# A change to a kernel

A Trainium2 kernel in Tile. Each change is traced through the code before it is run; then its result is given, and at the end why.

## The inputs

From the reference program:

~~~python
kernel_name = 'mk_conv_seq_d2_conv_nhwc256_1bb9ec'
~~~

The reference program's inputs, by name, type and shape:

~~~text
x: float32 [4, 64, 64, 256]
L0_conv_Wq: float32 [256, 32]
L0_conv_bq: float32 [32]
L0_conv_Wk: float32 [256, 32]
L0_conv_bk: float32 [32]
L0_conv_Wv: float32 [256, 256]
L0_conv_bv: float32 [256]
L0_conv_gamma: float32 []
L1_conv_w_perc: float32 [768, 1, 3, 3]
L1_conv_b_perc: float32 [768]
L1_conv_w_up1: float32 [512, 768, 1, 1]
L1_conv_b_up1: float32 [512]
L1_conv_w_up2: float32 [256, 512, 1, 1]
L1_conv_b_up2: float32 [256]
L1_conv_w_qkv: float32 [768, 256]
L1_conv_b_qkv: float32 [768]
~~~

## The kernel

This version passes the check below. Parts that the changes do not touch are left out, as marked.

~~~python
from contextlib import ExitStack
from itertools import chain
import concourse.bass as bass
import concourse.tile as tile
from concourse import mybir
from concourse.masks import make_identity
from concourse._compat import with_exitstack
F32 = mybir.dt.float32
AF = mybir.ActivationFunctionType
ALU = mybir.AluOpType
AX = mybir.AxisListType
PSUM = bass.MemoryType.PSUM
P = 128
B, H, W, C = 4, 64, 64, 256
N = H * W
CQK = C // 8
CH = C // P
HP, WP = H + 2, W + 2
NB = 512
RB = NB // W
NBLK = N // NB
NT = N // P
TPB = NB // P
TAPS = 9
KR, KW = 4, W // 2
HALO = KR // 2
QR, QW = KR + 2, KW + 1
UP = KR // 2 + 1
MULT = 3
NPC = MULT * CH
HID = 2 * C
NHC = HID // P
NEG = -1.0e30
GRP = P // CQK
NG = NT // GRP
# ... lines 36 to 41 stand in the diff
def attention_then_perception_kernel(
    ctx: ExitStack,
    tc: tile.TileContext,
# ... lines 45 to 48 left out
    b_v: bass.AP,
# ... lines 50 to 60 left out
):
    nc = tc.nc
    const = ctx.enter_context(tc.tile_pool(name="const", bufs=1))
    def loaded(src, name, shape=None, queue=None):
        t = const.tile(list(shape or src.shape), F32, tag=name, name=name)
        (queue or nc.sync).dma_start(out=t, in_=src)
        return t
# ... lines 68 to 70 left out
    def unshifted():
        fctx = ExitStack()
        pool = fctx.enter_context(tc.tile_pool(name="fast", bufs=1))
# ... lines 74 to 76 left out
        def tile_of(shape, tag, name, bufs=1):
            return pool.tile(shape, F32, tag=tag, name=name, bufs=bufs)
        def bank(tag, name):
            return psum.tile([P, NB], F32, tag=tag, name=name, bufs=2)
        turns = ["m"]
# ... lines 82 to 93 stand in the diff
        wv = loaded(w_v, "wv", queue=nc.scalar)
# ... lines 95 to 101 stand in the diff
                out=bqk2[r * CQK : (r + 1) * CQK, :], in_=b_qk[:, r % 2 : r % 2 + 1]
            )
        renew(2)
        renew(3)
        nc.gpsimd.memset(ones, 1.0)
# ... lines 107 to 113 stand in the diff
            m = near[r * KW : (r + 1) * KW]
            for half in range(2):
                for sign in (1, -1):
# ... lines 117 to 124 left out
        ident = tile_of([P, NB], "lsum", "ident")[:, :P]
# ... lines 126 to 128 left out
        for q in range(0, P, SQ):
            part = fold[q : q + SQ].rearrange("p (j r) -> p j r", r=SQ)
            nc.gpsimd.affine_select(
                out=part, in_=part, compare_op=ALU.not_equal, fill=1.0,
                base=0, pattern=[[0, P // SQ], [-1, SQ]], channel_multiplier=1,
            )
        def watch(values):
            n = values.free_size()
            for i in range(0, n, C):
                at = watched[:, : min(C, n - i)]
                nc.gpsimd.tensor_tensor(at, at, values[:, i : min(n, i + C)], ALU.add)
        queries, keys, values, staged = {}, {}, {}, {}
        packed = tc.dram_tile([CQK, B * N], F32, name="packed")
        def fetch(s):
            b, g = divmod(s, NBLK)
            if 2 <= s < NBLK:
                if s == 2:
                    both = tile_of([P, NHC, NB], "hid", "xc_2_3")
                    staged[2], staged[3] = both[:, :CH], both[:, CH:]
                elif s == NBLK - 1:
                    t = tile_of([P, CH, UP + RB, W], "lq", f"xc_{s}")
                    staged[s] = t[:, :, UP:, :].rearrange("p c h w -> p c (h w)")
                elif s > 3:
                    t = tile_of([P, CH, 2, HALO + RB, KW], "h", f"xc_{s}", 3)
                    staged[s] = t.rearrange("p c a h w -> p (c a h w)")[:, : CH * NB].rearrange(
                        "p (c n) -> p c n", c=CH
                    )
# ... lines 156 to 170 stand in the diff
                for r in range(2):
                    nc.tensor.matmul(
                        ps[2 * r * CQK : 2 * (r + 1) * CQK, :],
# ... lines 174 to 176 left out
            st = tile_of([P, NB], "st", f"st_{s}")
            nc.scalar.activation(st, ps, AF.Identity, bias=bqk2)
            if s == 0:
                queries[0] = tile_of([P, NB], "qa", "qa_0", 2)
                for j in range(GRP):
                    nc.sync.dma_start(
                        out=queries[0][j * CQK : (j + 1) * CQK, :], in_=st[:CQK, :]
# ... lines 184 to 190 stand in the diff
                        out=keys[s + r][j * CQK : (j + 1) * CQK, :],
                        in_=st[at + CQK : at + 2 * CQK, bass.ts(j, P)],
                    )
                if s + r:
                    nc.sync.dma_start(
                        out=packed[:, bass.ts(s + r, NB)], in_=st[at : at + CQK, :]
                    )
        def project_v(s, pair, tag="m"):
            xc = staged[s]
            if pair == 0:
                values[s] = tile_of([P, TPB, C], "v", f"v_{s}", NBLK + 1)
            ps = bank(tag, f"v_{s}_{pair}")
            for i in range(2):
                for kin in range(CH):
                    nc.tensor.matmul(
                        ps[:, i * C : (i + 1) * C],
# ... lines 207 to 217 stand in the diff
            return [lambda: project_v(s, 0), lambda: project_v(s, 1)] + pair
        def spread_queries(s):
            queries[s] = tile_of([P, NB], "qa", f"qa_{s}", 2)
            for j in range(GRP):
                nc.sync.dma_start(
                    out=queries[s][j * CQK : (j + 1) * CQK, :],
                    in_=packed[:, bass.ts(s, NB)],
                )
        energies, weights, sums, accs, lsums, lrdens = {}, {}, {}, {}, {}, {}
        parts_, inverses, turneds = {}, {}, {}
        DIRECT = NSLOT - LAG_HID - 1
        def energy(s, G):
            e = epsum.tile([P, GRP, NB], F32, tag="e", name=f"e_{s}_{G}", bufs=1)
            key = keys[s - s % NBLK + G]
            for j in range(GRP):
                rows = slice(j * CQK, (j + 1) * CQK)
                nc.tensor.matmul(
                    e[:, j, :], lhsT=key[rows, :], rhs=queries[s][rows, :],
# ... lines 236 to 238 left out
        def weight(s, G, half):
            p = tile_of([P, 2, NB], "p", f"p_{s}_{G}_{half}", 3)
# ... lines 241 to 255 left out
        def add_up(s, G, half):
            p = weights[s, G, half]
            if G == 0 and half == 0:
                sums[s] = tile_of([P, 2, NB], "den", f"den_{s}")
                nc.vector.tensor_copy(sums[s], p)
                return
            den = sums[s]
            nc.vector.tensor_tensor(den, den, p, ALU.add)
            if G == NG - 1 and half == 1:
                nc.vector.tensor_tensor(den[:, 0, :], den[:, 0, :], den[:, 1, :], ALU.add)
# ... lines 266 to 270 left out
        def partial_sums(s):
            a = shared(s)
            parts_[s] = tile_of([P, 2, NJ], "parts", f"parts_{s}")
            turneds[s] = tile_of([P, CH, NB], "xc", f"turned_{s}", 2)
            todo = [sums[s][:, 0, :]] + ([] if a is None else [lsums.pop(a)])
            for i, t in enumerate(todo):
                nc.vector.transpose(turneds[s][:, i, :], t)
                nc.vector.tensor_reduce(
                    parts_[s][:, i, :], squares(turneds[s][:, i, :]), axis=AX.X, op=ALU.add
                )
            watch(parts_[s][:, : len(todo), :].rearrange("p i j -> p (i j)"))
        def on_all(values, turned, out):
            nc.vector.tensor_copy(
                squares(turned), values.unsqueeze(2).to_broadcast([P, NJ, SQ])
# ... lines 285 to 291 stand in the diff
            given = parts_.pop(s).rearrange("p i j -> p (i j)")[:, :n]
            nc.tensor.matmul(ps, lhsT=fold, rhs=given, start=True, stop=True)
# ... lines 294 to 304 stand in the diff
                    nc.vector.scalar_tensor_tensor(
# ... lines 306 to 348 stand in the diff
                        acc, win, AF.Identity, bias=bperc[:, half, j : j + 1], scale=wt
# ... lines 350 to 372 stand in the diff
            ps = job_bank(f"hid_{s}_{d}")
            for i in range(NPC):
                nc.tensor.matmul(
                    ps, lhsT=wup1[:, i, bass.ts(d, P)], rhs=percs[s][i],
                    start=(i == 0), stop=(i == NPC - 1),
                )
            nc.scalar.activation(hids[s][:, d, :], ps, AF.Gelu, bias=bup1[:, d : d + 1])
        def below(s):
            hs[s] = tile_of([P, CH, 2, HALO + RB, KW], "h", f"h_{s}", 3)
            if s == 0:
                nc.vector.memset(hs[s][:, :, :, :HALO, :], 0.0)
            else:
                nc.scalar.copy(hs[s][:, :, :, :HALO, :], hs[s - 1][:, :, :, RB:, :])
            if s == NSLOT:
                nc.vector.memset(hs[s][:, :, :, HALO : 2 * HALO, :], 0.0)
# ... lines 388 to 394 stand in the diff
            for d in range(NHC):
                nc.tensor.matmul(
                    ps, lhsT=wup2[:, d, bass.ts(c, P)], rhs=hids[s][:, d, :],
                    start=(d == 0), stop=(d == NHC - 1),
                )
            for half in range(2):
                cols = slice(half * KW, (half + 1) * KW)
                nc.vector.scalar_tensor_tensor(
# ... lines 403 to 409 stand in the diff
        wg = pool.tile([P, CH, C], F32, tag="wg", name="wg")
        small = pool.tile([P, 2 * CH + 1], F32, tag="small", name="small")
# ... lines 412 to 424 stand in the diff
                        nc.tensor.transpose(
                            ps[:, d * C + kin * P : d * C + (kin + 1) * P],
                            w[:, kin, bass.ts(d, P)], ident,
                        )
                nc.vector.tensor_copy(t, ps.rearrange("p (d c) -> p d c", c=C))
                turned.append(t)
                yield
            wq, wk = turned
            ps = job_bank("wg")
            for kin in range(CH):
                for d in range(CH):
                    nc.tensor.matmul(
                        ps[:, kin * C : (kin + 1) * C],
                        lhsT=wq[:, d, bass.ts(kin, P)], rhs=wk[:, d, :],
# ... lines 439 to 441 left out
            yield
            ps = job_bank("small")
            nc.vector.memset(small, 0.0)
            bq, bk = blqk[:, :CH], blqk[:, CH:]
            for at, (w, b) in enumerate(((wk, bq), (wq, bk))):
                for i in range(CH):
                    for d in range(CH):
                        nc.tensor.matmul(
                            ps[:, 2 * at + i : 2 * at + i + 1],
                            lhsT=w[:, d, bass.ts(i, P)], rhs=b[:, d : d + 1],
# ... lines 452 to 461 left out
        def guide(s, i):
# ... lines 463 to 473 left out
            nc.scalar.activation(
                guides[0][:, i, UP:, :].rearrange("p h w -> p (h w)"), ps, AF.Identity,
                bias=bg[:, i : i + 1],
# ... lines 477 to 483 left out
        def border(s):
# ... lines 485 to 487 left out
            parts = [
# ... lines 489 to 491 left out
            if row is not None:
                parts.append((slice(n_side, n_side + W), lambda h: h[:, row]))
            for to, of in parts:
                for kin in range(CH):
                    nc.tensor.matmul(
                        ps[0:1, to], lhsT=wc[:, kin : kin + 1], rhs=of(pixels(s, kin)),
                        start=(kin == 0), stop=(kin == CH - 1),
                    )
            n = parts[-1][0].stop
            one = pad[0:1, :]
            nc.scalar.activation(one[:, :n], ps[0:1, :n], AF.Exp, bias=bc, scale=-(C**-0.5))
            nc.gpsimd.tensor_scalar(one[:, :n], one[:, :n], 3.0, None, ALU.mult)
            if row is not None:
                ends = one[:, n_side : n : W - 1]
                nc.gpsimd.tensor_scalar(ends, ends, 2.0 / 3.0, None, ALU.mult)
        def keys_of(s, t, half, kin):
            return hs[s][:, kin, half, t * KR : (t + 1) * KR, :].rearrange("p h w -> p (h w)")
        def local_values(s, t):
            ps = job_bank(f"lv_{s}_{t}")
# ... lines 511 to 516 left out
                    )
            for half in range(2):
                if s < NSLOT - 2:
# ... lines 520 to 526 stand in the diff
                if s >= NSLOT - 1:
                    square = tile_of([P, 2, NB], "den", f"lv_{s}_{t}_{half}_2")[:, 0, :C]
                    nc.gpsimd.tensor_tensor(square, lv, lv, ALU.mult)
                    watch(square)
        def pieces(s):
            return (
                ((s, 0), slice(0, 3), slice(3, 6)),
                ((s, 1), slice(1, 7), slice(0, 6)),
                ((s + 1, 0), slice(5, 8), slice(0, 3)),
            )
        def columns(half):
            return slice(half * (KW - 1), half * (KW - 1) + QW)
        def scores(s, half):
            g = s % NBLK
            ps = job_bank(f"s_{s}_{half}")
            tiles, rows, top = (2, QR, 0) if s < NSLOT else (1, UP, RB)
            n = tiles * rows * QW
            for t in range(tiles):
                for kin in range(CH):
                    nc.tensor.matmul(
                        ps[:, t * QR * QW : t * QR * QW + rows * QW].rearrange(
# ... lines 548 to 550 left out
                        rhs=guides[0][:, kin, top + t * KR : top + t * KR + rows, columns(half)],
                        start=(kin == 0), stop=(kin == CH - 1),
                    )
            if s < NSLOT - 2:
# ... lines 555 to 561 stand in the diff
                if s == NSLOT:
                    p = late[s][:, half * C : half * C + QR * QW]
            near_ws[s, half] = p.rearrange("p (t h w) -> p t h w", h=QR, w=QW)
            nc.scalar.activation(p[:, :n], ps[:, :n], AF.Exp, scale=C**-0.5)
            engine = nc.vector if s >= NSLOT - 2 else nc.gpsimd
            pv = p[:, :n].rearrange("p (t n) -> p t n", t=tiles)
            mask = near[:, half, :rows, :].rearrange("p h w -> p (h w)")
            engine.tensor_tensor(
                pv, pv, mask.unsqueeze(1).to_broadcast([P, tiles, rows * QW]), ALU.mult
            )
            if g == 0:
                nc.gpsimd.memset(p[P // 2 :, : UP * QW], 0.0)
                if s < NSLOT:
# ... lines 575 to 577 left out
        def local_sum(s):
            t = tile_of([P, NB], "lsum", f"lsum_{s}")
            tv = t.rearrange("p (h w) -> p h w", w=W)
            nc.gpsimd.memset(t, 0.0)
            for half in range(2):
                for (block, t_), rows, of in pieces(s):
                    to = tv[:, rows, columns(half)]
                    nc.gpsimd.tensor_tensor(to, to, near_ws[block, half][:, t_, of, :], ALU.add)
            one = t[0:1, :].rearrange("p (h w) -> p h w", w=W)
            edge = one[:, :, 0 : W : W - 1]
            nc.gpsimd.tensor_tensor(edge, edge, pad_side[0:1], ALU.add)
            row = edge_row(s)
            if row is not None:
                nc.gpsimd.tensor_tensor(one[:, row, :], one[:, row, :], pad_line[0:1], ALU.add)
            lsums[s] = t
        def local_total(s):
            ps = bank("acc", f"ld_{s}") if s >= DIRECT else job_bank(f"ld_{s}")
            totals[s] = ps
            if s < DIRECT:
                nc.tensor.matmul(ps, lhsT=ones, rhs=lsums.pop(s), start=True, stop=True)
                return
            pv = ps.rearrange("p (h w) -> p h w", w=W)
            todo = [
                (pv[:, rows, columns(half)], near_ws[block, half][:, t, of, :])
                for half in range(2) for (block, t), rows, of in pieces(s)
            ]
            todo.append((pv[:, :, 0 : W : W - 1], pad_side))
            if edge_row(s) is not None:
                todo.append((pv[:, edge_row(s), :], pad_line))
            for i, (to, p) in enumerate(todo):
                nc.tensor.matmul(
                    to, lhsT=ones, rhs=p, start=(i == 0), stop=(i == len(todo) - 1),
                    skip_group_check=True,
                )
        def local_reciprocal(s):
            inverse = tile_of([P, 2, NJ], "inverse", f"linverse_{s}")[:, 0, :]
# ... lines 614 to 620 stand in the diff
            b, g = divmod(s, NBLK)
            ps = job_bank(f"lo_{s}_{c}")
            pv = ps.rearrange("p (h w) -> p h w", w=W)
            todo = [(half, *piece) for half in range(2) for piece in pieces(s)]
            for i, (half, (block, t), rows, of) in enumerate(todo):
                nc.tensor.matmul(
                    pv[:, rows, columns(half)],
                    lhsT=lvs[block, t, half][:, bass.ts(c, P)],
# ... lines 629 to 635 stand in the diff
            engine, res = nc.gpsimd, o
            if s >= DIRECT and s != NSLOT - 2:
                if c == 0:
                    results[s] = tile_of([P, CH, NB], "xc", f"res_{s}", 2)
                engine, res = nc.vector, results[s][:, c, :]
            ov, rv = (t.rearrange("p (h a w) -> p h a w", a=2, w=KW) for t in (o, res))
            engine.tensor_tensor(rv, ov, pixels(s, c), ALU.add)
            nc.sync.dma_start(out=out[b, :, c, bass.ts(g, NB)], in_=res)
        def job(f, s, *args, n=NSLOT):
            return [lambda: f(s, *args)] if 0 <= s < n else []
        fetch(0)
        fetch(1)
# ... lines 648 to 655 stand in the diff
            project_v(1, i)
        project_qk(2)
        energy(0, 0)
        weight(0, 0, 0)
        weight(0, 0, 1)
# ... lines 661 to 666 stand in the diff
            fetch(s)
            fetch(s + 1)
            project_qk(s)
        early_jobs = [lambda: early(4), *projections(3), lambda: early(6)]
        early_jobs += [*projections(4)[:2], *projections(5), *projections(6)[:2], *projections(7)]
# ... lines 672 to 687 stand in the diff
            nxt = []
            if g == NBLK - 1 and b + 1 < B:
                nxt = [projections(slot + 1 + i) for i in range(NBLK)]
                for i in range(2):
# ... lines 692 to 711 stand in the diff
                ]
                conv = chain(conv, perceive(slot - 1, upper))
                n_steps += NPC * (TAPS - 1 + 3)
            for point in range(points):
                G, half = divmod(point, 2)
                after = slot + (G + 1) // NG, (G + 1) % NG
                if half == 0:
                    if G == NG // 2 and slot + 1 < NSLOT:
                        spread_queries(slot + 1)
                    if G == NG // 2:
                        for do in job(border, k - 1):
                            do()
                    if after[0] < NSLOT:
                        energy(*after)
                if after[0] < NSLOT:
                    weight(*after, half)
                for do in jobs[point]:
                    do()
                product(slot, G, half)
                if point == 0:
                    add_up(slot, 0, 0)
                if point < points - 1:
# ... lines 734 to 740 stand in the diff
                    next(combine)
                    blqk = loaded(b_lqk, "blqk")
                    wperc = loaded(w_perc, "wperc")
                    bperc = loaded(b_perc, "bperc")
# ... lines 745 to 750 stand in the diff
                if nxt and half == 1:
                    for do in nxt[G]:
                        do()
                    if slot and G + 2 < NBLK:
                        fetch(slot + 1 + G + 2)
            for _ in conv:
                pass
            if slot < NSLOT - 1:
                next(finish(slot))
# ... lines 760 to 764 left out
        last = NSLOT - 1
        conv = perceive(last, whole)
        def run(*jobs):
            for f, s, *args, steps in jobs:
                f(s, *args)
                for _ in range(steps):
                    next(conv, None)
        finishing = finish(last, ((0, 1), (1, RB)))
        next(finishing)
        run((guide, last - 2, 0, 0), (guide, last - 2, 1, 0))
        for _ in perceive(last - 1, lower):
            pass
        next(finishing)
        run(
            (scores, last - 2, 0, 0), (scores, last - 2, 1, 0),
            (hidden, last - 1, 0, 6), (hidden, last - 1, 1, 6), (hidden, last - 1, 2, 6),
            (local_total, last - 3, 0), (border, last - 2, 0), (hidden, last - 1, 3, 6),
            (update, last - 1, 0, 4), (update, last - 1, 1, 4), (local_values, last - 1, 0, 2),
            (guide, last - 1, 0, 2), (local_values, last - 1, 1, 2), (guide, last - 1, 1, 2),
            (scores, last - 1, 0, 2), (scores, last - 1, 1, 2), (local_total, last - 2, 0),
            (border, last - 1, 0),
        )
        for _ in conv:
            pass
        next(finishing)
        run(
            (hidden, last, 0, 0), (local_reciprocal, last - 3, 0), (hidden, last, 1, 0),
            (local_product, last - 3, 0, 0), (local_product, last - 3, 1, 0),
            (local_reciprocal, last - 2, 0), (hidden, last, 2, 0),
            (local_product, last - 2, 0, 0), (hidden, last, 3, 0), (local_product, last - 2, 1, 0),
            (update, last, 0, 0), (update, last, 1, 0), (below, NSLOT, 0),
            (local_values, last, 0, 0), (guide, last, 0, 0), (local_values, last, 1, 0),
            (guide, last, 1, 0), (local_values, NSLOT, 0, 0),
            (scores, last, 0, 0), (scores, last, 1, 0), (local_total, last - 1, 0),
            (local_reciprocal, last - 1, 0), (border, last, 0), (scores, NSLOT, 0, 0),
            (scores, NSLOT, 1, 0), (local_product, last - 1, 0, 0),
            (local_product, last - 1, 1, 0), (local_total, last, 0), (local_reciprocal, last, 0),
            (local_product, last, 0, 0), (local_product, last, 1, 0),
        )
        good = tile_of([P, 3], "good", "good")
        nc.vector.tensor_reduce(good[:, 0:1], watched, axis=AX.X, op=ALU.add)
        nc.vector.tensor_scalar(good[:, 1:2], good[:, 0:1], -WATCH_MAX, None, ALU.is_ge)
        nc.vector.scalar_tensor_tensor(
            good[:, 2:3], good[:, 0:1], WATCH_MAX, good[:, 1:2], ALU.is_le, ALU.mult
        )
        ps = bank("m", "good_sum")
# ... lines 811 to 817 stand in the diff
        xpool = sctx.enter_context(tc.tile_pool(name="x", bufs=2))
        ps_acc = sctx.enter_context(tc.tile_pool(name="ps_acc", bufs=4, space=PSUM))
# ... lines 820 to 823 left out
        def load_x(b):
            t = xpool.tile([P, CH, HP * WP], F32, tag="xp", name=f"xps_{b}")
            nc.sync.dma_start(out=t, in_=x[b])
# ... lines 827 to 832 stand in the diff
        nc.scalar.dma_start(out=bqk, in_=b_qk)
        ident = own.tile([P, P], F32, tag="ident", name="ident")
        make_identity(nc, ident)
        zrow = own.tile([P, WP], F32, tag="zrow", name="zrow")
        nc.gpsimd.memset(zrow, 0.0)
        mask = own.tile([P, 4, WP], F32, tag="mask", name="mask")
        nc.gpsimd.memset(mask, 0.0)
        for half in range(2):
            m = mask[half * W : (half + 1) * W]
            nc.gpsimd.affine_select(
                out=m, in_=m, compare_op=ALU.is_ge, fill=NEG,
                base=0, pattern=[[0, 4], [1, WP]], channel_multiplier=-1,
            )
            nc.gpsimd.affine_select(
                out=m, in_=m, compare_op=ALU.is_ge, fill=NEG,
                base=2, pattern=[[0, 4], [-1, WP]], channel_multiplier=1,
            )
            nc.gpsimd.memset(m[:, half, :], NEG)
        def layer0_shifted(b, xp, pool, ppool):
            xv = xp.rearrange("p c (h w) -> p c h w", w=WP)
            def tokens(kin, row, rows):
                return xv[:, kin, 1 + row : 1 + row + rows, 1 : 1 + W]
            qa = pool.tile([CQK + 1, N], F32, tag="qa", name=f"qas_{b}")
            ka = pool.tile([CQK + 1, N], F32, tag="ka", name=f"kas_{b}")
            v = pool.tile([P, NT, C], F32, tag="v", name=f"vs_{b}")
            nc.gpsimd.memset(ka[CQK : CQK + 1, :], 1.0)
            for g in range(NBLK):
                cols = bass.ts(g, NB)
                xc = ppool.tile([P, CH, NB], F32, tag="xc", name=f"xcs_{b}_{g}", bufs=2)
# ... lines 862 to 916 left out
            for g in range(NBLK):
# ... lines 918 to 942 left out
                rden = ppool.tile([P, NB], F32, tag="rden", name=f"rdens_{b}_{g}", bufs=1)
                nc.vector.reciprocal(rden, dps)
                for c in range(CH):
# ... lines 946 to 949 left out
                    dst = tokens(c, g * RB, RB)
# ... lines 951 to 953 left out
        def layer1_shifted(b, xp, pool):
            xv = xp.rearrange("p c (h w) -> p c h w", w=WP)
            hs, qs, ks, vbs, vas = {}, {}, {}, {}, {}
            def pointwise(k):
                perc = pool.tile([P, NPC, NB], F32, tag="perc", name=f"percs_{b}_{k}", bufs=2)
                for i in range(NPC):
                    half, j = divmod(i, MULT)
                    acc = perc[:, i, :].rearrange("p (h w) -> p h w", w=W)
                    for tap in range(TAPS):
                        dy, dx = divmod(tap, 3)
                        win = xv[:, half, k * RB + dy : k * RB + dy + RB, dx : dx + W]
# ... lines 965 to 973 left out
                hid = pool.tile([P, NHC, NB], F32, tag="hid", name=f"hids_{b}_{k}", bufs=2)
# ... lines 975 to 998 left out
            def project(k):
# ... lines 1000 to 1004 left out
                for i in range(2 * CH):
# ... lines 1006 to 1011 left out
                    if i < CH:
                        dst, src = q[:, i, :], ps
                    else:
                        dst = kk[:, i - CH, :, 1 : 1 + W]
# ... lines 1016 to 1049 left out
            def local_attention(k):
                va, vb, q = outer_values(k), vbs[k], qs[k]
                oT = [bank(ps_acc, "acc", f"oTs_{b}_{k}_{c}") for c in range(CH)]
                for t in range(TPB):
                    r = k * RB + 2 * t
                    s = bank(ps_m, "m", f"ss_{b}_{k}_{t}")
                    for slot, row, rows in ((0, r + 2, 1), (1, r - 1, 1), (2, r, 2)):
                        dst = s[:, slot * WP : (slot + rows) * WP]
                        lhsT = q[:, :, bass.ts(t, P)]
                        if not 0 <= row < H:
                            nc.tensor.matmul(
                                dst, lhsT=lhsT[:, 0, :], rhs=zrow, start=True, stop=True
                            )
                            continue
                        blk, at = divmod(row, RB)
                        for kin in range(CH):
                            nc.tensor.matmul(
                                dst, lhsT=lhsT[:, kin, :],
# ... lines 1068 to 1082 left out
                    rden = pool.tile([P, 1], F32, tag="rd1", name=f"rd1s_{b}_{k}_{t}", bufs=2)
# ... lines 1084 to 1094 left out
                    nc.scalar.copy(pTs.rearrange("p u n -> p (u n)"), pT[:, : 2 * P])
                    for c in range(CH):
                        for u, vals in ((0, va), (1, vb)):
                            nc.tensor.matmul(
                                oT[c][:, bass.ts(t, P)],
                                lhsT=vals[:, t, bass.ts(c, P)], rhs=pTs[:, u, :],
# ... lines 1101 to 1103 left out
                for c in range(CH):
                    nc.vector.tensor_tensor(o[:, c, :], oT[c], hs[k][:, c, :], ALU.add)
                nc.sync.dma_start(out=out[b, :, :, bass.ts(k, NB)], in_=o)
            for k in range(NBLK + 1):
                if k < NBLK:
# ... lines 1109 to 1113 left out
        for b in range(B):
            xp = xp_next
# ... lines 1116 to 1119 left out
            ) as ppool:
                layer0_shifted(b, xp, pool, ppool)
            with tc.tile_pool(name=f"l1_{b}", bufs=2) as pool:
# ... lines 1123 to 1129 stand in the diff
    import numpy as np
    import concourse.bacc as bacc
    from concourse.bass_utils import run_bass_kernel_spmd as run
# ... lines 1133 to 1135 left out
    xp = np.zeros((B, P, CH, HP, WP), a["x"].dtype)
    xp[:, :, :, 1 : 1 + H, 1 : 1 + W] = a["x"].reshape(B, H, W, CH, P).transpose(0, 4, 3, 1, 2)
    b_qkv = a["L1_conv_b_qkv"]
    laid = {
        "x": xp.reshape(B, P, CH, HP * WP),
# ... lines 1141 to 1143 left out
        "b_v": a["L0_conv_bv"].reshape(1, C),
        "gamma": a["L0_conv_gamma"].reshape(1, 1),
        "w_perc": a["L1_conv_w_perc"].reshape(CH, P, MULT, TAPS).transpose(1, 0, 2, 3),
        "b_perc": a["L1_conv_b_perc"].reshape(CH, P, MULT).transpose(1, 0, 2),
        "w_up1": a["L1_conv_w_up1"].reshape(HID, CH, P, MULT).transpose(2, 1, 3, 0).reshape(P, NPC, HID),
# ... lines 1149 to 1163 left out
    args.append(nc.dram_tensor("out_0", (B, P, CH, N), F32, kind="ExternalOutput").ap())
# ... lines 1165 to 1169 left out
~~~

## The check

Each version is built for the chip and then run in the instruction-level simulator with its race detector on. The run must end, and the outputs must be finite and agree with the reference within bounds. A version can fail by a data race, a semaphore race, a deadlock, NaN or inf, wrong values, a read of memory that it has not written, or a refusal by the build. The simulator fills memory that was never written with NaN and refuses most reads of bytes that still belong to an earlier tile. Tile gives a tile its slot at its first write; tiles of one tag take their slots in the order in which the code first writes them, while other ready work may be reordered; a deadlock over slots is found when the kernel is built. The race detector takes semaphore waits and drains, with what follows from them, as order. Queue order serves between TensorE's matmuls and transposes, except in the row-tile case below; on another engine it does not order a compute instruction's write after an earlier compute instruction's read, whatever the distance. It also counts as data races, when nothing orders them, two engines on one PSUM bank and 32-partition quadrant, reads included; two matmuls from different row tiles of one tiling mode into one bank and quadrant; and two Pool instructions in which different Q7 cores both read or both write the same 16 partitions, the cores being counted from each operand's start partition. A wait on an engine's compute instruction covers its earlier compute instructions. Most reads of SBUF or PSUM bytes last written under another tensor's name are refused, padding included.

## Change 1, to the kernel above

~~~diff
--- before.py
+++ after.py
@@ -36,6 +36,7 @@
 SQ = 32
 NJ = NB // SQ
 NSLOT = B * NBLK
+RING = 4
 WATCH_MAX = 1.0e22
 LAG_PERC, LAG_HID, LAG_ATT = 2, 3, 5
 @with_exitstack
@@ -82,12 +83,15 @@
         def job_bank(name):
             turns.append(turns.pop(0))
             return bank("m", name) if turns[-1] == "m" else turns[-1](name)
-        xp = pool.tile([P, CH, HP * WP], F32, tag="xp", name="xp")
+        RP = RING * RB + 2
+        xp = pool.tile([P, CH, RP * WP], F32, tag="xp", name="xp")
         xv = xp.rearrange("p c (h w) -> p c h w", w=WP)
+        def ring(slot):
+            return 1 + slot % RING * RB
         def renew(slot, cs=slice(0, CH)):
             b, g = divmod(slot, NBLK)
-            at = slice((1 + g * RB) * WP, (1 + (g + 1) * RB) * WP)
-            nc.sync.dma_start(out=xp[:, cs, at], in_=x[b, :, cs, at])
+            to, of = (slice(r * WP, (r + RB) * WP) for r in (ring(slot), 1 + g * RB))
+            nc.sync.dma_start(out=xp[:, cs, to], in_=x[b, :, cs, of])
         wqk = pool.tile([P, CH, 2, CQK], F32, tag="wqk", name="wqk")
         nc.scalar.dma_start(out=wqk, in_=w_qk)
         renew(0, slice(0, 1))
@@ -95,7 +99,6 @@
         renew(0, slice(1, 2))
         renew(1, slice(0, 1))
         renew(1, slice(1, 2))
-        bv = loaded(b_v.partition_broadcast(P), "bv", [P, C], nc.scalar)
         bqk2 = pool.tile([P, 1], F32, tag="bqk2", name="bqk2")
         for r in range(4):
             nc.scalar.dma_start(
@@ -107,7 +110,7 @@
         nc.gpsimd.memset(watched, 0.0)
         for c in range(CH):
             nc.gpsimd.memset(xp[:, c, 0:WP], 0.0)
-            nc.gpsimd.memset(xp[:, c, (HP - 1) * WP :], 0.0)
+            nc.gpsimd.memset(xp[:, c, (RP - 1) * WP :], 0.0)
         near = pool.tile([P, 2, QR, QW], F32, tag="near", name="near")
         nc.gpsimd.memset(near, 1.0)
         for r in range(KR):
@@ -156,15 +159,15 @@
             else:
                 staged[s] = tile_of([P, CH, NB], "xc", f"xc_{s}", 2)
             rows = x[b].rearrange("p c (h w) -> p c h w", w=WP)
-            at = slice(1 + g * RB, 1 + (g + 1) * RB)
+            at, of = (slice(r, r + RB) for r in (1 + g * RB, ring(s)))
             for c in range(CH):
                 to = staged[s][:, c, :].rearrange("p (h w) -> p h w", w=W)
-                if b > 0:
+                if s >= RING:
                     nc.sync.dma_start(out=to, in_=rows[:, c, at, 1 : 1 + W])
                 elif c == 0:
-                    nc.vector.tensor_copy(to, xv[:, c, at, 1 : 1 + W])
+                    nc.vector.tensor_copy(to, xv[:, c, of, 1 : 1 + W])
                 else:
-                    nc.scalar.copy(to, xv[:, c, at, 1 : 1 + W])
+                    nc.scalar.copy(to, xv[:, c, of, 1 : 1 + W])
         def project_qk(s):
             ps = bank("m", f"qk_{s}")
             for kin in range(CH):
@@ -184,7 +187,7 @@
                     )
             for r in range(2):
                 at = 2 * r * CQK
-                keys[s + r] = tile_of([P, P], "ka", f"ka_{s + r}", NBLK + 2)
+                keys[s + r] = tile_of([P, P], "ka", f"ka_{s + r}", NBLK + 1)
                 queue = nc.sync if s + r else nc.scalar
                 for j in range(GRP):
                     queue.dma_start(
@@ -207,11 +210,8 @@
                         lhsT=xc[:, kin, bass.ts(2 * pair + i, P)], rhs=wv[:, kin, :],
                         start=(kin == 0), stop=(kin == CH - 1),
                     )
-            nc.vector.tensor_tensor(
-                values[s][:, 2 * pair : 2 * pair + 2, :],
-                ps.rearrange("p (t c) -> p t c", c=C),
-                bv.unsqueeze(1).to_broadcast([P, 2, C]),
-                ALU.add,
+            nc.scalar.copy(
+                values[s][:, 2 * pair : 2 * pair + 2, :], ps.rearrange("p (t c) -> p t c", c=C)
             )
         def projections(s):
             pair = [lambda: project_qk(s)] if s % 2 == 0 else []
@@ -285,7 +285,6 @@
             )
             nc.vector.transpose(out, turned)
         def finish(s, parts=((0, RB),)):
-            g = s % NBLK
             acc = accs.pop(s)
             n = NJ * (1 if shared(s) is None else 2)
             ps = bank("m", f"dps_{s}")[:, :n]
@@ -294,11 +293,10 @@
             inverse = tile_of([P, 2, NJ], "inverse", f"inverse_{s}")
             inverses[s] = inverse
             nc.vector.reciprocal(inverse.rearrange("p i j -> p (i j)")[:, :n], ps)
-            rden = tile_of([P, NB], "rden", f"rden_{s}", 2)
+            rden = sums.pop(s)[:, 1, :]
             on_all(inverse[:, 0, :], turneds[s][:, 0, :], rden)
             watch(inverse.rearrange("p i j -> p (i j)")[:, :n])
-            sums.pop(s)
-            os = [tile_of([P, NB], "o", f"o_{s}_{c}", 3) for c in range(CH)]
+            os = [tile_of([P, NB], "o", f"o_{s}_{c}", 2) for c in range(CH)]
             for r0, r1 in parts:
                 n = slice(r0 * W, r1 * W)
                 for c, o in enumerate(os):
@@ -306,43 +304,68 @@
                         o[:, n], acc[c][:, n], gam[:, 0:1], rden[:, n], ALU.mult, ALU.mult
                     )
                 for c, o in enumerate(os):
-                    dst = xv[:, c, 1 + g * RB + r0 : 1 + g * RB + r1, 1 : 1 + W]
-                    nc.vector.tensor_tensor(
-                        dst, o[:, n].rearrange("p (h w) -> p h w", w=W), dst, ALU.add
+                    dst = xv[:, c, ring(s) + r0 : ring(s) + r1, 1 : 1 + W]
+                    nc.vector.scalar_tensor_tensor(
+                        dst, o[:, n].rearrange("p (h w) -> p h w", w=W), gbv[:, c : c + 1], dst,
+                        ALU.add, ALU.add,
                     )
                 if len(parts) > 1:
                     yield
+            if s < NSLOT - 1:
+                rim(s)
             for o in os:
                 watch(o)
             yield
+        def rim(s):
+            g = s % NBLK
+            if g == RING - 1:
+                nc.scalar.copy(xv[:, :, 0, :], xv[:, :, RP - 2, :])
+            elif g == NBLK - 1:
+                nc.gpsimd.memset(xv[:, :, 0, :], 0.0)
+            if g == RING:
+                nc.scalar.copy(xv[:, :, RP - 1, :], xv[:, :, 1, :])
+            elif (g == 0 and s > 0) or s == NSLOT - 2:
+                nc.gpsimd.memset(xv[:, :, RP - 1, :], 0.0)
         def local_denominator(s):
             at = s + LAG_ATT - 1
-            lrdens[s] = tile_of([P, NB], "rden", f"lrden_{s}", 2)
+            lrdens[s] = tile_of([P, NB], "rden", f"lrden_{s}")
             on_all(inverses[at][:, 1, :], turneds[at][:, 1, :], lrdens[s])
-        percs, hids, hs = {}, {}, {}
-        NPERC = NPC + 3
+        percs, mixes, hids, hs = {}, {}, {}, {}
+        NPERC = MULT + 1
+        LOWER, MIX3, UPPER, UPPER2, MIX1, MIX2, MIX4 = range(7)
+        def perc_tile(name):
+            return tile_of([P, 7, C], "perc", name, NPERC)
+        thirds = []
+        def late_tile(name):
+            if not thirds:
+                t = perc_tile(name).rearrange("p s n -> p (s n)")
+                thirds[:] = [t[:, i * NB : (i + 1) * NB] for i in range(3)]
+            return thirds.pop(0)
         def spare(name):
             return tile_of([P, TPB, C], "v", name, NBLK + 1).rearrange(
                 "p (a t) c -> p a (t c)", a=2
             )
-        def perceive(s, parts):
-            g = s % NBLK
-            ahead = s >= NSLOT - LAG_PERC
+        def perceive(s, steps):
+            at = ring(s) - 1
             percs.setdefault(s, {})
             def begin(i):
-                if not ahead:
-                    perc = tile_of([P, NB], "perc", f"perc_{s}_{i}", NPERC)
-                else:
+                if s >= NSLOT - LAG_PERC:
                     if i % 2 == 0:
                         percs[s, i] = spare(f"perc_{s}_{i}")
-                    perc = percs[s, i - i % 2][:, i % 2, :]
-                percs[s][i] = perc
+                    percs[s][i] = percs[s, i - i % 2][:, i % 2, :]
+                else:
+                    upper, j = divmod(i, MULT)
+                    if not upper:
+                        mixes[s, j] = perc_tile(f"perc_{s}_{j}")
+                    percs[s][i] = mixes[s, j][:, 2 * upper : 2 * upper + 2, :].rearrange(
+                        "p s n -> p (s n)"
+                    )
                 tap_of(i, 0, 0, RB)
             def tap_of(i, tap, r0, r1):
                 half, j = divmod(i, MULT)
                 dy, dx = divmod(tap, 3)
                 acc = percs[s][i].rearrange("p (h w) -> p h w", w=W)[:, r0:r1, :]
-                win = xv[:, half, g * RB + dy + r0 : g * RB + dy + r1, dx : dx + W]
+                win = xv[:, half, at + dy + r0 : at + dy + r1, dx : dx + W]
                 wt = wperc[:, half, j, tap : tap + 1]
                 if tap == 0:
                     nc.scalar.activation(
@@ -350,23 +373,78 @@
                     )
                 else:
                     nc.vector.scalar_tensor_tensor(acc, win, wt, acc, ALU.mult, ALU.add)
-            for i, taps, r0, r1 in parts:
-                if taps[0] == 0:
-                    if i not in percs[s]:
-                        begin(i)
-                    if ahead and i + 1 < NPC:
-                        begin(i + 1)
-                for tap in taps:
-                    if tap > 0:
-                        tap_of(i, tap, r0, r1)
-                        yield
-        whole = [(i, range(TAPS), 0, RB) for i in range(NPC)]
+            for i, tap, *rows in steps:
+                if tap is None:
+                    t = mixes[s, i]
+                    to, a, b, op = rows
+                    nc.vector.tensor_tensor(t[:, to, :], t[:, a, :], t[:, b, :], op)
+                    yield
+                elif tap > 0:
+                    tap_of(i, tap, *rows)
+                    yield
+                elif i not in percs[s]:
+                    begin(i)
+        def by_turns(outputs, taps, r0, r1):
+            return [(i, tap, r0, r1) for tap in taps for i in outputs]
+        MIXED = (
+            (MIX1, MIX3, UPPER2, ALU.add), (MIX3, LOWER, MIX3, ALU.subtract),
+            (MIX2, MIX1, LOWER, ALU.subtract), (MIX4, UPPER, MIX2, ALU.subtract),
+        )
+        mixed = [
+            step for j in range(MULT)
+            for step in by_turns((j, j + MULT), range(TAPS), 0, RB) + [(j, None, *m) for m in MIXED]
+        ]
+        pairs = [(i, i + 1) for i in range(0, NPC, 2)]
+        whole = [step for p in pairs for step in by_turns(p, range(TAPS), 0, RB)]
         LOW = TAPS - 3
         upper = [
-            part for i in range(NPC)
-            for part in ((i, range(LOW), 0, RB), (i, range(LOW, TAPS), 0, RB - 1))
+            step for p in pairs
+            for step in by_turns(p, range(LOW), 0, RB) + by_turns(p, range(LOW, TAPS), 0, RB - 1)
         ]
-        lower = [(i, range(LOW, TAPS), RB - 1, RB) for i in range(NPC)]
+        lower = by_turns(range(NPC), range(LOW, TAPS), RB - 1, RB)
+        wmix = pool.tile([P, 4, MULT, C], F32, tag="wmix", name="wmix")
+        def mix_weights():
+            y = [[wup1[:, i * MULT : (i + 1) * MULT, bass.ts(j, C)] for j in range(2)] for i in range(2)]
+            for to, a, b in (
+                (0, y[0][1], y[0][0]), (1, y[1][1], wmix[:, 0]), (2, y[1][1], y[0][1]),
+                (3, y[1][0], wmix[:, 1]),
+            ):
+                nc.gpsimd.tensor_tensor(wmix[:, to], a, b, ALU.subtract)
+        def hidden_part(s, d, part):
+            if d == 0 and part == 0:
+                hids[s] = tile_of([P, NHC, NB], "hid", f"hid_{s}")
+            q = hids[s].rearrange("p d (a n) -> p (d a) n", a=2)
+            q11, q21, q12, q22 = 2 * d, 2 * d + 1, 2 * d + 4, 2 * d + 5
+            y11, y21 = (lambda j, u=u: wup1[:, u + j, bass.ts(d, P)] for u in (0, MULT))
+            y22 = lambda j: wup1[:, MULT + j, bass.ts(d + 2, P)]
+            t1, t2, t3, t4 = (lambda j, i=i: wmix[:, i, j, bass.ts(d, P)] for i in range(4))
+            def products(name, *todo):
+                ps = job_bank(f"hid_{s}_{d}_{name}")
+                for n, (w, kind) in enumerate(todo):
+                    for j in range(MULT):
+                        nc.tensor.matmul(
+                            ps[:, n * C : (n + 1) * C], lhsT=w(j), rhs=mixes[s, j][:, kind, :],
+                            start=(j == 0), stop=(j == MULT - 1),
+                        )
+                return ps.rearrange("p (a n) -> p a n", a=2)
+            def add(to, a, b):
+                nc.vector.tensor_tensor(to, a, b, ALU.add)
+            def twice(t):
+                return t.unsqueeze(1).to_broadcast([P, 2, C])
+            if part == 0:
+                nc.scalar.copy(q[:, q22, :], products("a", (y11, LOWER))[:, 0, :])
+                bc = products("bc", (y21, UPPER), (t2, MIX2))
+                add(q[:, q11 : q22 + 1 : q22 - q11, :], bc, twice(q[:, q22, :]))
+            else:
+                de = products("de", (t3, MIX3), (t1, MIX1))
+                both = q[:, q21 : q12 + 1 : q12 - q21, :]
+                add(both, de, twice(q[:, q22, :]))
+                add(q[:, q22, :], q[:, q21, :], de[:, 1, :])
+                add(both, products("gf", (t4, UPPER2), (y22, MIX4)), both)
+                for i in (d, d + 2):
+                    nc.scalar.activation(
+                        hids[s][:, i, :], hids[s][:, i, :], AF.Gelu, bias=bup1[:, i : i + 1]
+                    )
         def hidden(s, d):
             if d == 0:
                 hids[s] = tile_of([P, NHC, NB], "hid", f"hid_{s}")
@@ -388,7 +466,6 @@
         def pixels(s, c):
             return hs[s][:, c, :, HALO:, :].rearrange("p a h w -> p h a w")
         def update(s, c):
-            g = s % NBLK
             if c == 0:
                 below(s)
             ps = job_bank(f"dx_{s}_{c}")
@@ -403,7 +480,7 @@
                     hs[s][:, c, half, HALO:, :],
                     ps.rearrange("p (h w) -> p h w", w=W)[:, :, cols],
                     bup2[:, c : c + 1],
-                    xv[:, c, 1 + g * RB : 1 + (g + 1) * RB, 1 + cols.start : 1 + cols.stop],
+                    xv[:, c, ring(s) : ring(s) + RB, 1 + cols.start : 1 + cols.stop],
                     ALU.add, ALU.add,
                 )
         guides, lvs, near_ws, late, results, totals = [], {}, {}, {}, {}, {}
@@ -412,13 +489,16 @@
         bg, wc, bc = small[:, :CH], small[:, CH : 2 * CH], small[0:1, 2 * CH :]
         def combine_steps():
             names, ws, turned = ("wq", "wk"), [], []
+            ins, outs = (
+                perc_tile(f"wqk_{name}").rearrange("p s n -> p (s n)") for name in ("in", "turned")
+            )
             for i, name in enumerate(names):
-                w = tile_of([P, CH, C], "perc", f"{name}_in", NPERC)
+                w = ins[:, i * NB : (i + 1) * NB].rearrange("p (k c) -> p k c", c=C)
                 nc.sync.dma_start(out=w, in_=w_qkv[:, :, i * C : (i + 1) * C])
                 ws.append(w)
             yield
-            for name, w in zip(names, ws):
-                t = tile_of([P, CH, C], "perc", f"{name}_turned", NPERC)
+            for i, (name, w) in enumerate(zip(names, ws)):
+                t = outs[:, i * NB : (i + 1) * NB].rearrange("p (k c) -> p k c", c=C)
                 ps = job_bank(f"{name}_turning")
                 for d in range(CH):
                     for kin in range(CH):
@@ -520,7 +600,7 @@
                     lvs[s, t, half] = tile_of([P, C], "lv", f"lv_{s}_{t}_{half}", 8)
                 else:
                     if not half:
-                        late[s, t] = tile_of([P, NB], "perc", f"lv_{s}_{t}", NPERC)
+                        late[s, t] = late_tile(f"lv_{s}_{t}")
                     lvs[s, t, half] = late[s, t][:, half * C : (half + 1) * C]
                 lv = lvs[s, t, half]
                 nc.vector.tensor_tensor(lv, ps[:, half * C : (half + 1) * C], blv, ALU.add)
@@ -555,7 +635,7 @@
                 p = tile_of([P, 2 * QR * QW], f"lp{half}", f"lp_{s}_{half}", 2)
             else:
                 if s < NSLOT:
-                    late[s] = tile_of([P, NB], "perc", f"lp_{s}_{half}", NPERC)
+                    late[s] = late_tile(f"lp_{s}_{half}")
                 elif not half:
                     late[s] = tile_of([P, NB], "lsum", f"lp_{s}")
                 p = late[s][:, : 2 * QR * QW]
@@ -614,7 +694,7 @@
             turned = tile_of([P, NB], "st", f"lturned_{s}")
             nc.vector.transpose(turned, totals.pop(s))
             nc.vector.reciprocal(inverse, squares(turned)[:, :, 0])
-            lrdens[s] = tile_of([P, NB], "rden", f"lrden_{s}", 2)
+            lrdens[s] = tile_of([P, NB], "rden", f"lrden_{s}")
             on_all(inverse, turned, lrdens[s])
             watch(inverse)
         def local_product(s, c):
@@ -629,7 +709,7 @@
                     rhs=near_ws[block, half][:, t, of, :],
                     start=(i == 0), stop=(i == len(todo) - 1), skip_group_check=True,
                 )
-            o = tile_of([P, NB], "o", f"lo_{s}_{c}", 3)
+            o = tile_of([P, NB], "o", f"lo_{s}_{c}", 2)
             nc.vector.tensor_tensor(o, ps, lrdens[s], ALU.mult)
             if s < NSLOT - 1:
                 watch(o)
@@ -648,8 +728,6 @@
         project_v(0, 0, "acc")
         project_qk(0)
         project_v(0, 1, "acc")
-        for i in range(4, NBLK):
-            renew(i)
         fetch(2)
         fetch(3)
         for i in range(2):
@@ -661,6 +739,8 @@
         for i in range(2):
             project_v(2, i)
         gam = loaded(gamma.partition_broadcast(P), "gam", [P, 1])
+        gbv = loaded(b_v.rearrange("o (c p) -> p (o c)", p=P), "gbv")
+        nc.vector.tensor_scalar(gbv, gbv, gam[:, 0:1], None, ALU.mult)
         wlv = pool.tile([P, CH, C], F32, tag="wlv", name="wlv")
         combine = combine_steps()
         def early(s):
@@ -672,16 +752,17 @@
         points = 2 * NG
         for slot in range(NSLOT):
             b, g = divmod(slot, NBLK)
-            if b > 0:
+            if slot >= RING:
                 renew(slot)
             k, a = slot - LAG_HID, slot - LAG_ATT
             jobs = [
-                job(hidden, k, 0) + job(hidden, k, 1), job(local_denominator, a),
-                job(hidden, k, 2), job(local_product, a, 0), job(hidden, k, 3),
-                job(local_product, a, 1), job(update, k, 0), job(update, k, 1), [],
+                job(local_values, k - 1, 1) + job(hidden_part, k, 0, 0),
+                job(local_denominator, a) + job(hidden_part, k, 0, 1),
+                job(hidden_part, k, 1, 0), job(hidden_part, k, 1, 1),
+                job(local_product, a, 0), job(local_product, a, 1),
+                job(update, k, 0), job(update, k, 1), [],
                 job(guide, k, 0), job(guide, k, 1), job(scores, k, 0),
-                job(scores, k, 1) + job(local_sum, k - 1), job(local_values, k, 0),
-                job(local_values, k, 1), [],
+                job(scores, k, 1) + job(local_sum, k - 1), job(local_values, k, 0), [], [],
             ]
             if slot in (1, 2):
                 jobs[0] = [lambda: next(combine)] * 2
@@ -692,20 +773,22 @@
                     fetch(slot + 1 + i)
             if slot == 0:
                 nxt = [early_jobs[2 * i : 2 * i + 2] for i in range(NG)]
-            conv = perceive(slot - LAG_PERC, whole) if slot >= LAG_PERC else iter(())
-            n_steps, stepped = NPC * (TAPS - 1), 0
+            conv = perceive(slot - LAG_PERC, mixed) if slot >= LAG_PERC else iter(())
+            n_mixed = NPC * (TAPS - 1) + MULT * len(MIXED)
+            n_steps, stepped = n_mixed, 0
             if slot == NSLOT - 1:
                 jobs = [
-                    job(hidden, k, 0) + job(hidden, k, 1), job(local_denominator, a),
-                    job(hidden, k, 2), job(local_product, a, 0) + job(hidden, k, 3),
+                    job(local_values, k - 1, 1) + job(hidden_part, k, 0, 0),
+                    job(local_denominator, a) + job(hidden_part, k, 0, 1),
+                    job(hidden_part, k, 1, 0), job(hidden_part, k, 1, 1) + job(local_product, a, 0),
                     job(update, k, 0), job(update, k, 1) + job(local_product, a, 1),
                     job(local_values, k, 0) + job(guide, k, 0),
                     job(local_values, k, 1) + job(guide, k, 1),
-                    job(scores, k, 0) + job(hidden, k + 1, 0),
-                    job(scores, k, 1) + job(local_sum, k - 1) + job(hidden, k + 1, 1),
-                    job(hidden, k + 1, 2) + job(local_total, a + 1)
-                    + job(local_reciprocal, a + 1),
-                    job(hidden, k + 1, 3), job(update, k + 1, 0) + job(border, k),
+                    job(scores, k, 0) + job(hidden_part, k + 1, 0, 0),
+                    job(scores, k, 1) + job(local_sum, k - 1) + job(hidden_part, k + 1, 0, 1),
+                    job(local_total, a + 1) + job(local_reciprocal, a + 1)
+                    + job(hidden_part, k + 1, 1, 0),
+                    job(hidden_part, k + 1, 1, 1), job(update, k + 1, 0) + job(border, k),
                     job(local_product, a + 1, 0) + job(update, k + 1, 1),
                     job(local_product, a + 1, 1) + job(local_values, k + 1, 0),
                     job(local_values, k + 1, 1),
@@ -734,7 +817,10 @@
                     add_up(slot, *divmod(point + 1, 2))
                 else:
                     partial_sums(slot)
-                while stepped < min(n_steps, -(-(point + 1) * n_steps // (points - 2))):
+                to = min(n_steps, -(-(point + 1) * n_steps // (points - 2)))
+                if point < 3:
+                    to = min(to, n_mixed // MULT)
+                while stepped < to:
                     next(conv, None)
                     stepped += 1
                 if slot == 0 and point == NG:
@@ -745,6 +831,7 @@
                     wup1 = loaded(w_up1, "wup1")
                     bup1 = loaded(b_up1, "bup1")
                     wup2 = loaded(w_up2, "wup2")
+                    mix_weights()
                     bup2 = loaded(b_up2, "bup2")
                     nc.sync.dma_start(out=wlv, in_=w_qkv[:, :, 2 * C :])
                     blv = loaded(b_lv.partition_broadcast(P), "blv", [P, C])
@@ -811,7 +898,7 @@
         nc.tensor.matmul(ps[:, :1], lhsT=ones, rhs=good[:, 2:3], start=True, stop=True)
         nc.vector.tensor_scalar(bad, ps[:, :1], P - 0.5, None, ALU.is_lt)
         fctx.close()
-        return wv, bv, gam, wperc, bperc, wup1, bup1, wup2, bup2, blqk, blv
+        return wv, gam, wperc, bperc, wup1, bup1, wup2, bup2, blqk, blv
     def shifted():
         sctx = ExitStack()
         own = sctx.enter_context(tc.tile_pool(name="own", bufs=1))
@@ -827,6 +914,8 @@
             return t
         wqk = own.tile([P, CH, 2, CQK], F32, tag="wqk", name="wqk")
         nc.scalar.dma_start(out=wqk, in_=w_qk)
+        bv = own.tile([P, C], F32, tag="bv", name="bv")
+        nc.scalar.dma_start(out=bv, in_=b_v.partition_broadcast(P))
         wqkv = own.tile([P, CH, 3 * C], F32, tag="wqkv", name="wqkv")
         nc.scalar.dma_start(out=wqkv, in_=w_qkv)
         bqk = own.tile([CQK, 2], F32, tag="bqk", name="bqk")
@@ -1123,7 +1212,7 @@
                 layer1_shifted(b, xp, pool)
         sctx.close()
     with tc.manual_schedule():
-        wv, bv, gam, wperc, bperc, wup1, bup1, wup2, bup2, blqk, blv = unshifted()
+        wv, gam, wperc, bperc, wup1, bup1, wup2, bup2, blqk, blv = unshifted()
     with tc.If(nc.values_load(bad[0:1, 0:1]) > 0):
         shifted()
 def kernel(**inputs):
~~~

### Trace

1. Hunks in order.
   - `RING = 4`. `xp` shrinks from 66 to `RP` = 34 rows, with `ring(slot)` = 1 + slot%4*8. `renew` writes ring rows.
   - The const `bv` leaves the fast path. The bottom memset moves to row 33.
   - `fetch` copies from the ring for s<4, otherwise it loads from `x`.
   - Tag "ka" goes from 10 to 9 slots. `project_v` becomes a plain ScalarE copy out of PSUM.
   - `finish`: `rden` becomes `den[:,1,:]`, "o" goes 3 to 2, the bias enters through `gbv`, and `rim` is added. "rden" goes 2 to 1.
   - Tag "perc" becomes 4 tiles of [P,7,C]. `perceive` takes steps. `wmix`, `mix_weights` and `hidden_part` are new.
   - `combine_steps` and the late tiles use the larger perc tiles. `local_values(.,1)` moves to the next slot. The step cap is changed. `shifted` loads its own `bv`.

2. Ring reuse. Does `renew(slot)` overwrite rows still needed? At slot 4 it replaces slot 0's rows 1..8. `perceive(1)` read slot 0's last row in slot 3, and `for _ in conv: pass` drained it there. `update(0)` also ran in slot 3. In slot 4 `perceive(2)` reads rows 16..25 and `update(1)` rows 9..16. Slot 31 replaces slot 27, while `update(28)` and `perceive(29)` need only 28 and later. The reuse distance is just sufficient.

3. Halo rows.
   - Row 0 starts at zero for `perceive(0)` in slot 2. `rim(3)` copies row 32 into it for `perceive(4)` in slot 6. `rim(7)` zeroes it before `perceive(8)` in slot 10.
   - Row 33: `rim(4)` copies row 1 for `perceive(3)` in slot 5. `rim(8)` zeroes it for `perceive(7)` in slot 9. `rim(28)` serves `perceive(27)` in slot 29, and `rim(30)` zeroes it for `perceive(31)` in the tail.
   - The side columns come from the zero-padded `x` and are copied whole. The image boundaries therefore carry the right rows.

4. `fetch`: s=0..3 read the ring after `renew(0..3)` and before any `finish` changes it. For s>=4 the source is DRAM, so the removed `renew(4..7)` leaves no reader behind.

5. Bias. The softmax weights sum to one, so gamma*(att+bv) equals gamma*att plus gamma*bv. `gbv` is loaded with `p=P`, so its element [p,c] is channel c*128+p, matching `x`'s (CH, P) layout. `gam` is loaded on the line before. Its DRAM source has a last dim of step 128; the Trainium skill's DMA page says a strided last dim lowers to one descriptor per element, which is 256 tiny pieces in all, slow but not forbidden.

6. Keys with 9 slots. At slot 7, G=0, `energy(7,0)` and `energy(7,1)` are already issued when `project_qk(8)` writes keys 8 and 9. Eight are held, one is free, and key 0 is releasable. At G=2 keys 10 and 11 come after `energy(7,3)`; at G=6 keys 14 and 15 come after `energy(7,7)`. No key waits for a later energy.

7. `rden` inside `den`. `add_up` folds half 1 into half 0 and `partial_sums` reads `[:,0,:]`; then `on_all` writes `[:,1,:]`. The next `den` tile is written in `add_up(slot+1,0,0)`, after `finish(slot)`. In the tail, the "den" squares of `local_values(31)` follow the third `next(finishing)`. Two "o" tiles suffice, since no `local_product` falls between the parts of `finish(last)`. `lrden` with one slot: `local_denominator` at point 1, products at 4 and 5; in slot 31 products at 3 and 5, then the reciprocal of 27 at point 10; tail reciprocals each follow the previous pair of products.

8. Perc slots: could four tiles deadlock? Slot s+3 holds `mixes[s,0..2]` until `hidden_part(s,1,1)` at point 3, leaving one for `mixes[s+1,0]`. One j yields 16 taps and 4 mixes, 20 steps. Ordinary slots reach 5, 9, 13 steps at points 0..2. Slot 31 has 60+66=126 steps: 9, 18, then 27 capped by `n_mixed // MULT` = 20. The 20th `next` stops on the last mix, before `begin(1)`. Point 3 runs its jobs before stepping. At startup `ins` and `outs` take two; `ins` is last read in slot 1 and `outs` at slot 2's point 0, ahead of that point's steps.

9. Late tiles. Slots 30 to 32 request nine 512-column pieces: lv 2+2+1 and scores 2+2. Three pieces fit each 1792-column tile, so three tiles are needed, after `hidden_part(29,1,1)` at point 11. The spares for `perceive(30)` start near step 61 at point 6, when values 24..26 are already consumed.

10. Seven-product algebra. Slots are x11=LOWER, x12=MIX3 initially, x21=UPPER, x22=UPPER2. `MIXED` gives S1=x12+x22, S3=x11-x12, S2=S1-x11, S4=x21-S2, and each in-place operand is still intact when read. `mix_weights` gives T1=y12-y11, T2=y22-T1, T3=y22-y12 and y21-T2. Part 0: q22=P1, then q11=P1+P2 and q22=P1+P6. Part 1: q21=U2+P7, q12=U2+P5, q22=U3+P5, then q21 gains the y21-T2 term and q12 gains y22·S4. This is the Winograd identity.

11. Indices. For d=1: q11=2, q21=3, q12=6, q22=7. The slice 2:8:5 gives 2 and 7, and 3:7:3 gives 3 and 6. Gelu then covers rows d and d+2, all four quarters written.

12. PSUM in `products`: two 256-column groups in one bank, the first finished before the second's `start`. The PSUM page says the clear touches bits and not data, so the first product survives. Each VectorE add has one PSUM input. The add writing q22 while reading broadcast q22 meets each element in place, in its second block only.

13. Moved `local_values(k-1,1)`. At slot k+3 point 0 the "lv" tiles of k-2 and k-1 total 8, the pool size. `local_product(k-2)` at points 4 and 5 needs (k-2,0), (k-2,1), (k-1,0), all present. `hs[k-1]` is live. In slot 31, 28's tiles bring the count to 8 at point 7, and 29's follow `local_product(27,1)` in point 13's list.

14. Space in bytes per partition. Added: perc 28672-18432=10240, `wmix` 12288, `gbv` padded 32; total 22560. Freed: `xp` 16896, rden 2048, o 2048, ka 512, bv 1024; total 22528. Net growth is 32 bytes; the full total cannot be formed from the printed lines.

15. `wmix` is written by Pool after `wup1` loads at slot 0 point 8 and first read in slot 3. All operands start at partition 0, so each Q7 core keeps its own partitions. `shifted` names its own `bv`.

16. Weighing: no certain fault was found. The riskiest new access is the second perc tile of `perceive(29)` in slot 31, closed by `to = min(to, n_mixed // MULT)`. Small remaining risks are the 32-byte growth and a builder check on the strided `gbv` load. The forecast is that the version passes.

Verdict before the run: it passes the check (chance of passing: 84 in 100).

### Result

The version passed the check. It also gave the right result on a Trainium2 chip.

## Why change 1 passed

A near version deadlocked:

~~~text
DeadlockException: Deadlock detected!
Tile xc_9_2673 (needed by I-2674, InstDMACopy from kernel.py::166) is waiting for a slot of tag 'xc' of pool 'fast' (bufs=2); all of that tag's slots are held by turned_6_2646, xc_8_2670.
If the tiles on a line above must be live at the same time, raise bufs= for their tag or give some of them another tag.
  line 1253, in kernel: with tile.TileContext(nc) as tc:
~~~

From that version to this one:

~~~diff
--- before.py
+++ after.py
@@ -757,6 +757,7 @@
             k, a = slot - LAG_HID, slot - LAG_ATT
             jobs = [
-                job(local_values, k - 1, 1) + job(hidden_part, k, 0, 0), job(hidden_part, k, 0, 1),
-                job(hidden_part, k, 1, 0), job(local_denominator, a) + job(hidden_part, k, 1, 1),
+                job(local_values, k - 1, 1) + job(hidden_part, k, 0, 0),
+                job(local_denominator, a) + job(hidden_part, k, 0, 1),
+                job(hidden_part, k, 1, 0), job(hidden_part, k, 1, 1),
                 job(local_product, a, 0), job(local_product, a, 1),
                 job(update, k, 0), job(update, k, 1), [],
~~~

Tag "xc" has two slots, shared in slot 7 by the `fetch` tiles and the `turned_{s}` tiles. `local_denominator(s)` reads `turneds[at]` with `at = s + LAG_ATT - 1`, so in slot 7 (a = 2) it is the last reader of turned_6.

Before slot 7's points, `fetch(slot + 1 + i)` asks for xc_8 and xc_9. xc_9 needs turned_6's slot. The message says this: xc_9 waits while turned_6 and xc_8 hold both slots. At the end of point 1, `nxt[0]` runs `project_qk(8)`, which makes keys 8 and 9 and so needs xc_9, and xc_8 stays live until its projections.

The near version put `job(local_denominator, a)` at point 3. Likely cycle: TensorE stands at `project_qk(8)` waiting for xc_9; point 2's `hidden_part(k, 1, 0)` matmuls queue behind it; its VectorE adds wait for them; the VectorE `local_denominator` stands behind those adds; and turned_6 is never released. The message names the tile, the DMA that needs it, the tag and pool, and the holders, but not the rest of the cycle.

Here `job(local_denominator, a) + job(hidden_part, k, 0, 1)` runs at point 1, and `for do in jobs[point]` precedes `for do in nxt[G]`, so turned_6 is released first. The deciding rule comes from the message: a tile waits until a slot of its tag is free.

The trace in hindsight. The forecast was right, but no step examined tag "xc". Step 7 placed "`local_denominator` at point 1" only for the lrden slot; its duty to release turned_6 before `nxt[0]` was missed, and step 8's deadlock question covered only perc slots.

Step 8 is false where it says "Slot 31 has 60+66=126 steps": 126 is the budget `n_steps`, while the generators yield 60 + 48 = 108, as `upper` gives 5 + 3 per output, six times. `next(conv, None)` absorbs the surplus, and the 9, 18 and capped 20 still hold. Step 13 is false where it puts `local_product(27,1)` in "point 13's list": counted from 0, `job(local_product, a + 1, 1) + job(local_values, k + 1, 0)` is point 14, and point 13 holds `local_product(27,0)`; the order it relies on still holds.

The pass settles the 32-byte growth and the strided `gbv` load that step 16 left open.

To carry over. When jobs are regrouped in a slot schedule, find for each moved job which tagged tile it reads last, and check that it still precedes, on every in-order engine, the first work that needs a tile waiting for that slot.
